# A change to a kernel

A Trainium2 kernel in Tile. Each change is traced through the code before it is run; then its result is given, and at the end why.

## The inputs

From the reference program:

~~~python
kernel_name = 'mk_decoder_postln_d1_seqx_r2_1d0daa'
~~~

The reference program's inputs, by name, type and shape:

~~~text
x: float32 [8, 224, 512]
ctx_768: float32 [8, 750, 384]
L0_attn_norm_w: float32 [512]
L0_attn_Wq: float32 [512, 1024]
L0_attn_Wkv: float32 [512, 2048]
L0_attn_Wo: float32 [1024, 512]
L0_attn_q_gamma: float32 [16, 64]
L0_attn_k_gamma: float32 [16, 64]
L0_xattn_Wq: float32 [512, 1024]
L0_xattn_Wk: float32 [384, 1024]
L0_xattn_Wv: float32 [384, 1024]
L0_xattn_Wo: float32 [1024, 512]
L0_xattn_bo: float32 [512]
L0_ffn_w_gate: float32 [2048, 512]
L0_ffn_w_up: float32 [2048, 512]
L0_ffn_w_down: float32 [512, 2048]
~~~

## The kernel

This version passes the check below.

~~~python
from contextlib import ExitStack
import concourse.bass as bass
import concourse.tile as tile
from concourse import mybir
from concourse._compat import with_exitstack
from concourse.masks import make_identity
F32 = mybir.dt.float32
BF16 = mybir.dt.bfloat16
AF = mybir.ActivationFunctionType
ALU = mybir.AluOpType
AX = mybir.AxisListType
I32 = mybir.dt.int32
PSUM = bass.MemoryType.PSUM
ENGINES = {
    mybir.EngineType.PE,
    mybir.EngineType.DVE,
    mybir.EngineType.Activation,
    mybir.EngineType.Pool,
}
B, S, DIM = 8, 224, 512
SC, CD = 750, 384
HEADS, DH = 16, 64
INNER = HEADS * DH
HID = 2048
P = 128
Q32 = 32
KEYS = ((0, P), (P, S - P))
NT = len(KEYS)
NX = B * S // P
KD = DIM // P
KC = CD // P
NPAIR = HEADS // 2
CT = 125
NCT = SC // CT
HALF = SC // 2
QH = 4
NCHUNK = 4
CHUNK = DIM * HID // P // NCHUNK
PIECE = 1024
SOFTCLAMP = 50.0
SCALE = DH**-0.5
RMS_EPS = 1.1920928955078125e-07
LN_EPS = 1e-5
CLIP = 1e-5
ROUND = 12582912.0
@with_exitstack
def decoder_block(ctx: ExitStack, tc: tile.TileContext, a: dict, out: bass.AP):
    nc = tc.nc
    const = ctx.enter_context(tc.tile_pool(name="const", bufs=1))
    resid = ctx.enter_context(tc.tile_pool(name="resid", bufs=1))
    wpool = ctx.enter_context(tc.tile_pool(name="weights", bufs=4))
    stat = ctx.enter_context(tc.tile_pool(name="stat", bufs=4))
    x = [resid.tile([P, DIM], F32, name=f"x{i}") for i in range(NX)]
    x_in = a["x"].rearrange("b s d -> (b s) d")
    x_out = out.rearrange("b s d -> (b s) d")
    def load_x(i):
        nc.sync.dma_start(out=x[i], in_=x_in[i * P : (i + 1) * P, :])
    def load_w(name, k, n, part=0):
        w = wpool.tile([P, k, n], F32, tag="w", name=name)
        src = a[name][:, part * n : (part + 1) * n].rearrange("(k p) n -> p k n", p=P)
        for c in range(0, n, 512):
            nc.sync.dma_start(out=w[:, :, c : c + 512], in_=src[:, :, c : c + 512])
        return w
    ws = [wpool.tile([P, KD, INNER], F32, tag="w", name=n) for n in ("wq", "wk", "wv")]
    def load_half(j, c, by=KD):
        name, at = (("attn_Wq", 0), ("attn_Wkv", 0), ("attn_Wkv", INNER))[j]
        src = a[name].rearrange("(k p) n -> p k n", p=P)
        at += c * 512
        for k in range(0, KD, by):
            nc.sync.dma_start(
                out=ws[j][:, k : k + by, c * 512 : (c + 1) * 512],
                in_=src[:, k : k + by, at : at + 512],
            )
    norm_w = const.tile([P, KD, 1], F32, name="norm_w")
    nc.sync.dma_start(out=norm_w[:, :, 0], in_=a["norm_w"])
    load_x(0)
    load_x(1)
    load_half(0, 0, 1)
    load_half(1, 0, 2)
    gam = const.tile([P, 2, NPAIR, 1], F32, name="gam")
    nc.sync.dma_start(out=gam[:, 0, :, 0], in_=a["q_gamma"])
    nc.sync.dma_start(out=gam[:, 1, :, 0], in_=a["k_gamma"])
    load_half(2, 0)
    for i in range(2, NX // 2):
        load_x(i)
    for j in range(3):
        load_half(j, 1)
    wq, wk, wv = ws
    for i in range(NX // 2, NX):
        load_x(i)
    wo = load_w("attn_Wo", INNER // P, DIM)
    bo = const.tile([P, DIM], F32, name="bo")
    nc.sync.dma_start(out=bo, in_=a["xattn_bo"].partition_broadcast(P))
    ident = const.tile([P, P], F32, name="ident")
    make_identity(nc, ident)
    ident16 = const.tile([P, P], BF16, name="ident16")
    nc.vector.tensor_copy(ident16, ident)
    ones = const.tile([P, P], F32, name="ones")
    nc.gpsimd.memset(ones, 1.0)
    gscale = const.tile([P, 2, NPAIR, 1], F32, name="gscale")
    def rsqrt(y, v, tag):
        t = stat.tile(list(v.shape), F32, tag=f"rsq{tag}", name="rsq")
        nc.vector.tensor_scalar(
            t.bitcast(I32), v.bitcast(I32), 1, None, ALU.arith_shift_right
        )
        nc.vector.tensor_scalar(
            y.bitcast(I32), t.bitcast(I32), -1, 0x5F3759DF, ALU.mult, ALU.add
        )
        for _ in range(3):
            nc.vector.tensor_tensor(t, y, y, ALU.mult)
            nc.vector.scalar_tensor_tensor(t, t, -0.5, v, ALU.mult, ALU.mult)
            nc.vector.scalar_tensor_tensor(y, t, 1.5, y, ALU.add, ALU.mult)
    def statistics(y, mv, ve):
        st = stat.tile([P, 6], F32, name="ln_st")
        nc.vector.bn_stats(st, y)
        nc.vector.bn_aggr(mv, st)
        nc.vector.tensor_scalar(ve, mv[:, 1:2], LN_EPS, None, ALU.add)
    def layernorm(tiles):
        n = len(tiles)
        mv = stat.tile([P, n, 2], F32, tag=f"ln_mv{n}", name="ln_mv")
        ve = stat.tile([P, n, 1], F32, tag=f"ln_ve{n}", name="ln_ve")
        rs = stat.tile([P, n, 1], F32, tag=f"ln_rs{n}", name="ln_rs")
        for j, i in enumerate(tiles):
            statistics(x[i], mv[:, j, :], ve[:, j, :])
        rsqrt(rs[:, :, 0], ve[:, :, 0], str(n))
        for j, i in enumerate(tiles):
            nc.vector.tensor_scalar(
                x[i], x[i], mv[:, j, 0:1], rs[:, j, :], ALU.subtract, ALU.mult
            )
    def pieces(i):
        at = i * P
        while at < (i + 1) * P:
            b = at // S
            n = min((i + 1) * P, (b + 1) * S) - at
            yield b, at - b * S, at - i * P, n
            at += n
    needs = [
        range(-(-S * b // P), -(-S * (b + 1) // P)) for b in range(B)
    ]
    completes = [range(S * b // P, S * (b + 1) // P) for b in range(B)]
    def key_pieces(i):
        for b, c, at, n in pieces(i):
            while n:
                kt = c // P
                row = c % P
                m = min([n, P - row] + [64 if s == 64 else 32 for s in (row, at) if s])
                yield b, kt, row, at, m
                c, at, n = c + m, at + m, n - m
    def project_out(ps, oT, w, i, name, pairs=(0, NPAIR), mm=None):
        if pairs[0] == 0:
            mm = ps.tile([P, DIM], F32, tag="mm", name=name)
        c = i * P % (2 * S)
        n = min(P, 2 * S - c)
        for k in range(*pairs):
            for at, row, m in ((c, 0, n), (0, n, P - n)):
                if m:
                    nc.tensor.matmul(
                        mm[row : row + m, :],
                        lhsT=oT[:, k, at : at + m],
                        rhs=w[:, k, :],
                        start=(k == 0),
                        stop=(k == NPAIR - 1),
                    )
        return mm
    with tc.tile_pool(name="a_sb", bufs=2) as sb, tc.tile_pool(
        name="a_mm", bufs=4, space=PSUM
    ) as ps_mm, tc.tile_pool(name="a_sc", bufs=1, space=PSUM) as ps_sc, tc.tile_pool(
        name="a_ov", bufs=2, space=PSUM
    ) as ps_ov, tc.manual_schedule(engines=ENGINES):
        xnT = {}
        rms = stat.tile([P, NX], F32, name="rms", bufs=1)
        rms_rs = stat.tile([P, NX], F32, name="rms_rs", bufs=1)
        qkT, v, raw, norms, outs = {}, {}, {}, {}, {}
        def square(i):
            sq = sb.tile([P, DIM], F32, tag="sq_h", name="sq")
            nc.scalar.activation(sq, x[i], AF.Square, accum_out=rms[:, i : i + 1])
        def rms_norms(i0, i1):
            r = rms[:, i0:i1]
            nc.vector.tensor_scalar(r, r, 1.0 / DIM, RMS_EPS, ALU.mult, ALU.add)
            rsqrt(rms_rs[:, i0:i1], r, f"rms{i0}")
        def transpose_xn(i):
            tr = ps_mm.tile([P, KD, P], F32, tag="mm", name="tr_x")
            for k in range(KD):
                nc.tensor.transpose(tr[:, k, :], x[i][:, k * P : (k + 1) * P], ident)
            xnT[i] = sb.tile([P, KD, P], F32, name="xnT", bufs=4)
            nc.vector.tensor_tensor(
                xnT[i], tr, norm_w.to_broadcast([P, KD, P]), ALU.mult
            )
        def project_qk(i, which, c):
            mm = ps_mm.tile([P, 512], F32, tag="mm", name="mm_qk")
            for k in range(KD):
                nc.tensor.matmul(
                    mm,
                    lhsT=xnT[i][:, k, :],
                    rhs=(wq, wk)[which][:, k, c * 512 : (c + 1) * 512],
                    start=(k == 0),
                    stop=(k == KD - 1),
                )
            if which == 0:
                norms[i, c] = stat.tile([P, HEADS, 1], F32, name="h_ss")
            hs = norms[i, c][:, :, 0]
            qk = sb.tile([P, 512], F32, name="qk", bufs=4)
            raw[i, which, c] = qk
            nc.scalar.activation(qk, mm, AF.Identity, scale=rms_rs[:, i : i + 1])
            sq = sb.tile([P, 512], F32, tag="sq_h", name="sq_h")
            nc.gpsimd.tensor_tensor(sq, qk, qk, ALU.mult)
            nc.vector.tensor_reduce(
                hs[:, which * 8 : (which + 1) * 8],
                sq.rearrange("p (h d) -> p h d", d=DH), AX.X, ALU.add,
            )
            if which == 1:
                nc.vector.tensor_scalar(hs, hs, 1e-24, None, ALU.max)
                hr = stat.tile([P, HEADS, 1], F32, name="h_rs")
                rsqrt(hr[:, :, 0], hs, "h")
                for g in range(2):
                    part = raw[i, g, c].rearrange("p (h d) -> p h d", d=DH)
                    nc.vector.tensor_tensor(
                        part, part,
                        hr[:, g * 8 : (g + 1) * 8, :].to_broadcast([P, 8, DH]),
                        ALU.mult,
                    )
        def transpose_qk(i, which, g):
            qk = raw.pop((i, which, g))
            tr = ps_mm.tile([P, 4, P], F32, tag="mm", name="tr_qk")
            for j in range(4):
                nc.tensor.transpose(tr[:, j, :], qk[:, j * P : (j + 1) * P], ident)
            for b, c, at, n in pieces(i):
                if (b, which) not in qkT:
                    qkT[b, which] = sb.tile(
                        [P, NPAIR, S], F32, name=("qT", "kT")[which], bufs=3
                    )
                nc.vector.tensor_tensor(
                    qkT[b, which][:, 4 * g : 4 * g + 4, c : c + n],
                    tr[:, :, at : at + n],
                    gscale[:, which, 4 * g : 4 * g + 4, :].to_broadcast([P, 4, n]),
                    ALU.mult,
                )
        def project_v(i, c):
            mm = ps_mm.tile([P, 512], F32, tag="mm", name="mm_v")
            for k in range(KD):
                nc.tensor.matmul(
                    mm,
                    lhsT=xnT[i][:, k, :],
                    rhs=wv[:, k, c * 512 : (c + 1) * 512],
                    start=(k == 0),
                    stop=(k == KD - 1),
                )
            for b, kt, row, at, n in key_pieces(i):
                if (b, c) not in v:
                    v[b, c] = sb.tile([P, NT, 512], F32, name="v", bufs=5)
                nc.scalar.activation(
                    v[b, c][row : row + n, kt, :], mm[at : at + n, :], AF.Identity,
                    scale=rms_rs[at : at + n, i : i + 1],
                )
        def self_finish(i, part=0, parts=1):
            pairs = (part * NPAIR // parts, (part + 1) * NPAIR // parts)
            outs[i] = mm = project_out(
                ps_mm, oT, wo, i, "mm_o", pairs, outs.get(i)
            )
            if part == parts - 1:
                nc.vector.tensor_tensor(x[i], mm, x[i], ALU.add)
                due.append(i)
        def self_scores(b, hp):
            qT, kT = qkT[b, 0], qkT[b, 1]
            sc = ps_sc.tile([P, 2, 512], F32, name="sc_a")
            sc = sc[:, :, 0 : NT * S].rearrange("p j (t q) -> p j t q", t=NT)
            pr = sb.tile([P, 2, NT, S], F32, name="pr")
            for kt, (k0, n) in enumerate(KEYS):
                for j in range(2):
                    h0 = j * DH
                    nc.tensor.matmul(
                        sc[:n, j, kt, :],
                        lhsT=kT[h0 : h0 + DH, hp, k0 : k0 + n],
                        rhs=qT[h0 : h0 + DH, hp, :],
                        start=True,
                        stop=True,
                    )
            for kt, (_, n) in enumerate(KEYS):
                nc.scalar.activation(
                    pr[:n, :, kt], sc[:n, :, kt], AF.Tanh, scale=1.0 / SOFTCLAMP
                )
            for kt, (_, n) in enumerate(KEYS):
                nc.scalar.activation(
                    pr[:n, :, kt], pr[:n, :, kt], AF.Exp, scale=SOFTCLAMP * SCALE
                )
            psum = sb.tile([P, 2, S], F32, name="asm", bufs=1)
            n = KEYS[1][1]
            nc.gpsimd.tensor_copy(psum[n:], pr[n:, :, 0])
            nc.gpsimd.tensor_tensor(psum[:n], pr[:n, :, 0], pr[:n, :, 1], ALU.add)
            return pr, psum
        def self_values(b, hp, pr, psum):
            ov = ps_ov.tile([P, 2, 256], F32, name="ov_a")
            vt = v[b, hp // 4]
            for kt, (_, n) in enumerate(KEYS):
                for j in range(2):
                    h0, c = j * DH, (2 * hp + j) % 8 * DH
                    nc.tensor.matmul(
                        ov[h0 : h0 + DH, 0, :S],
                        lhsT=vt[:n, kt, c : c + DH],
                        rhs=pr[:n, j, kt, :],
                        start=(kt == 0),
                        stop=(kt == NT - 1),
                    )
            for j in range(2):
                h0 = j * DH
                nc.tensor.matmul(
                    ov[h0 : h0 + DH, 1, :S],
                    lhsT=ones[:, :DH],
                    rhs=psum[:, j, :],
                    start=True,
                    stop=True,
                )
            rc = sb.tile([P, S], F32, name="rc_a", bufs=1)
            nc.vector.reciprocal(rc, ov[:, 1, :S])
            c = b % 2 * S
            nc.vector.tensor_tensor(oT[:, hp, c : c + S], ov[:, 0, :S], rc, ALU.mult)
        def block(h):
            b, c = divmod(h, 2)
            tiles = list(needs[b])
            jobs = [(8, project_qk, i, which, c) for i in tiles for which in range(2)]
            vals = [(8, project_v, i, c) for i in tiles]
            turned = [(1, transpose_qk, i, which, c) for i in tiles for which in range(2)]
            ahead = []
            if c == 1 and b + 1 < B:
                ahead = [(1, transpose_xn, i) for i in needs[b + 1]]
            if len(tiles) == 2:
                return jobs + turned[:2] + vals[:1] + ahead + vals[1:] + turned[2:]
            return jobs + vals[:1] + ahead + vals[1:] + turned
        slots = [[] for _ in range(B * NPAIR)]
        for h in range(1, 2 * B):
            jobs = block(h)
            total, at = sum(j[0] for j in jobs), 0
            for j in jobs:
                n = 4 * h - 5 + 4 * (2 * at + j[0]) // (2 * total)
                slots[max(n, 0)].append(j)
                at += j[0]
        for b in range(1, B):
            done = completes[b - 1]
            slots[b * NPAIR][1:1] = [(16, self_finish, done[0])]
            if b == B - 1:
                for part in range(4):
                    slots[b * NPAIR + 4 + part].append(
                        (4, self_finish, done[1], part, 4)
                    )
            elif len(done) > 1:
                slots[b * NPAIR + 4].append((16, self_finish, done[1]))
        for i in needs[0]:
            transpose_xn(i)
        for i in needs[0]:
            square(i)
        rms_norms(0, 2)
        nc.vector.tensor_scalar(gscale, gam, 1.0, DH**0.5, ALU.add, ALU.mult)
        squares = list(range(2, NX))
        for n, (_, f, *args) in enumerate(block(0)):
            f(*args)
            if n < 4:
                for _ in range((1, 1, 2, 1)[n]):
                    square(squares.pop(0))
        rms_norms(2, NX // 2)
        oT = sb.tile([P, NPAIR, 2 * S], F32, name="oT", bufs=1)
        last, due = None, []
        for n, jobs in enumerate(slots):
            b, hp = divmod(n, NPAIR)
            got = self_scores(b, hp)
            if last:
                self_values(*last)
            last = (b, hp, *got)
            norm, due = due, []
            for _, f, *args in jobs:
                f(*args)
            if n >= 5 and squares:
                square(squares.pop(0))
                if not squares:
                    rms_norms(NX // 2, NX)
            for i in norm:
                layernorm([i])
            if n == (B - 1) * NPAIR + 4:
                xwk = load_w("xattn_Wk", KC, INNER)
                xwq = load_w("xattn_Wq", KD, INNER)
                xwv = load_w("xattn_Wv", KC, INNER)
        self_values(*last)
        for i in completes[B - 1]:
            self_finish(i)
        layernorm(due)
    wmean = const.tile([P, 3], F32, name="wmean")
    wscale = const.tile([P, 3], F32, name="wscale")
    parts = const.tile([P, 3, NCHUNK], F32, name="w_parts")
    dram = ctx.enter_context(tc.tile_pool(name="dram", bufs=1, space=bass.MemoryType.DRAM))
    ternary = [dram.tile([P, NCHUNK, CHUNK], BF16, name=f"tern{i}") for i in range(3)]
    wdeq = const.tile([P, 3], F32, name="wdeq")
    rounder = const.tile([P, 1], F32, name="rounder")
    nc.vector.memset(rounder, ROUND)
    unrounder = const.tile([P, 1], F32, name="unrounder")
    nc.vector.memset(unrounder, -ROUND)
    ln_mv = const.tile([P, NX, 2], F32, name="ln_mvs")
    ln_ve = const.tile([P, NX, 1], F32, name="ln_ves")
    ln_rs = const.tile([P, NX, 1], F32, name="ln_rss")
    x_mx = const.tile([P, NX, 1], F32, name="x_mx")
    x_qs = const.tile([P, NX, 1], F32, name="x_qs")
    x_deq = const.tile([P, NX, 2], F32, name="x_deq")
    quant = ctx.enter_context(tc.tile_pool(name="quant", bufs=1, reuse_waits="tile"))
    xqTs = {}
    def roots(i0, i1):
        rsqrt(ln_rs[:, i0:i1, 0], ln_ve[:, i0:i1, 0], f"c{i0}")
    def normalise_x(i):
        nc.vector.tensor_scalar(
            x[i], x[i], ln_mv[:, i, 0:1], ln_rs[:, i, :], ALU.subtract, ALU.mult
        )
        nc.vector.tensor_reduce(
            x_mx[:, i, :], x[i], AX.X, ALU.max, apply_absolute_value=True
        )
    def row_scale(qs, mx):
        nc.vector.tensor_scalar(mx, mx, CLIP, None, ALU.max)
        nc.vector.reciprocal(qs, mx)
        nc.vector.tensor_scalar(qs, qs, 127.0, None, ALU.mult)
    def row_scales(i0, i1):
        mx = x_mx[:, i0:i1, 0]
        row_scale(x_qs[:, i0:i1, 0], mx)
        for j in range(2):
            nc.vector.tensor_scalar(
                x_deq[:, i0:i1, j], mx, wdeq[:, j : j + 1], None, ALU.mult
            )
    def quantise_x(i):
        r = quant.tile([P, DIM], F32, name="xq_r")
        nc.scalar.activation(r, x[i], AF.Identity, bias=rounder, scale=x_qs[:, i, :])
        q = quant.tile([P, DIM], BF16, name="xq_q")
        nc.scalar.activation(q, r, AF.Identity, bias=unrounder)
        xqTs[i] = quant.tile([P, KD, P], BF16, name="xqT", bufs=3)
        nc.sync.dma_start_transpose(out=xqTs[i], in_=q)
    with tc.tile_pool(name="c_sb", bufs=2, reuse_waits="tile") as sb, tc.tile_pool(
        name="c_mm", bufs=7, space=PSUM, reuse_waits="tile"
    ) as ps_mm, tc.tile_pool(
        name="c_ov", bufs=1, space=PSUM, reuse_waits="tile"
    ) as ps_ov, tc.manual_schedule(engines=ENGINES):
        def load_context(b):
            cT = sb.tile([P, KC, SC], F32, name="cT", bufs=1)
            nc.sync.dma_start(
                out=cT, in_=a["ctxT"][b].rearrange("(k p) s -> p k s", p=P)
            )
            return cT
        cT = load_context(0)
        xwo = load_w("xattn_Wo", INNER // P, DIM)
        stage = sb.tile([P, 2, CHUNK], F32, name="w_stage", bufs=1)
        oT = sb.tile([P, NPAIR, 2 * S], F32, name="coT", bufs=1)
        mx = sb.tile([P, 2, S], F32, name="cmx", bufs=1)
        nc.vector.memset(mx, -3.0e38)
        xT = {}
        def stage_chunk(i, c, s):
            name = ("w_gateT", "w_upT", "w_downT")[i]
            kk = (HID // P if i == 2 else KD) // NCHUNK
            nc.sync.dma_start(
                out=stage[:, s, :].rearrange("p (k n) -> p k n", k=kk),
                in_=a[name].rearrange("(k p) n -> p k n", p=P)[:, c * kk : (c + 1) * kk, :],
            )
        def weight_sum(i, c, s):
            nc.scalar.activation(
                stage[:, s, :], stage[:, s, :], AF.Abs, accum_out=parts[:, i, c : c + 1]
            )
        def weight_means():
            tot = ps_mm.tile([P, 3, NCHUNK], F32, tag="mm", name="w_tot")
            nc.tensor.matmul(
                tot.rearrange("p i c -> p (i c)"),
                lhsT=ones,
                rhs=parts.rearrange("p i c -> p (i c)"),
                start=True,
                stop=True,
            )
            nc.vector.tensor_reduce(wmean, tot, AX.X, ALU.add)
            nc.vector.tensor_scalar(
                wmean, wmean, 1.0 / (DIM * HID), CLIP, ALU.mult, ALU.max
            )
            nc.vector.reciprocal(wscale, wmean)
            nc.vector.tensor_scalar(wdeq, wmean, 1.0 / 127.0, None, ALU.mult)
        def weight_round(i, c, s, h):
            piece = stage[:, s, h * PIECE : (h + 1) * PIECE]
            nc.scalar.activation(
                piece, piece, AF.Identity, bias=rounder, scale=wscale[:, i : i + 1]
            )
            return lambda: nc.vector.tensor_scalar(
                piece, piece, ROUND - 1.0, ROUND + 1.0, ALU.max, ALU.min
            )
        def weight_store(i, c, s, h):
            piece = stage[:, s, h * PIECE : (h + 1) * PIECE]
            w = sb.tile([P, PIECE], BF16, name="w_t", bufs=1)
            nc.scalar.activation(w, piece, AF.Identity, bias=unrounder)
            nc.sync.dma_start(
                out=ternary[i][:, c, h * PIECE : (h + 1) * PIECE], in_=w
            )
        def load_ternary(i, k, n):
            w = wpool.tile([P, k, n], BF16, tag="w", name=f"ternary{i}")
            nc.sync.dma_start(
                out=w.rearrange("p k n -> p (k n)"),
                in_=ternary[i].rearrange("p c n -> p (c n)"),
            )
            return w
        def weight_steps():
            chunks = [(i, c) for i in range(3) for c in range(NCHUNK)]
            stage_chunk(*chunks[0], 0)
            for n, (i, c) in enumerate(chunks):
                yield
                if n + 1 < len(chunks):
                    stage_chunk(*chunks[n + 1], (n + 1) % 2)
                weight_sum(i, c, n % 2)
            yield
            stage_chunk(*chunks[0], 0)
            weight_means()
            before = None
            for n, (i, c) in enumerate(chunks):
                for h in range(CHUNK // PIECE):
                    yield
                    if before:
                        weight_store(*before)
                    if h == 0 and n + 1 < len(chunks):
                        stage_chunk(*chunks[n + 1], (n + 1) % 2)
                    before = (i, c, n % 2, h)
                    late.append(weight_round(*before))
            yield
            weight_store(*before)
        def transpose_x(b):
            for i in needs[b]:
                tr = ps_mm.tile([P, KD, P], F32, tag="mm", name="tr_x1")
                for k in range(KD):
                    nc.tensor.transpose(
                        tr[:, k, :], x[i][:, k * P : (k + 1) * P], ident
                    )
                for pb, c, at, n in pieces(i):
                    if pb not in xT:
                        xT[pb] = sb.tile([P, KD, S], F32, name="xT")
                    nc.scalar.copy(xT[pb][:, :, c : c + n], tr[:, :, at : at + n])
        VN = QH * DH
        def values(cT, g, v, half):
            for c0, n in ((3 * half, 2), (3 * half + 2, 1)):
                mm = ps_mm.tile([CT, 2, VN], F32, tag="mm", name="mm_v")
                for i in range(n):
                    c = c0 + i
                    for k in range(KC):
                        nc.tensor.matmul(
                            mm[:, i, :],
                            lhsT=cT[:, k, c * CT : (c + 1) * CT],
                            rhs=xwv[:, k, g * VN : (g + 1) * VN],
                            start=(k == 0),
                            stop=(k == KC - 1),
                        )
                nc.scalar.copy(v[:, c0 : c0 + n, :], mm[:, 0:n, :])
        def keys(cT, hp, kT, c):
            mm = ps_mm.tile([P, HALF], F32, tag="mm", name="mm_k")
            for k in range(KC):
                nc.tensor.matmul(
                    mm,
                    lhsT=xwk[:, k, hp * P : (hp + 1) * P],
                    rhs=cT[:, k, c * HALF : (c + 1) * HALF],
                    start=(k == 0),
                    stop=(k == KC - 1),
                )
            nc.scalar.copy(kT[:, c * HALF : (c + 1) * HALF], mm)
        def queries(xT, hp):
            qT = sb.tile([P, S], F32, name="cqT")
            mm = ps_mm.tile([P, S], F32, tag="mm", name="mm_q")
            for k in range(KD):
                nc.tensor.matmul(
                    mm,
                    lhsT=xwq[:, k, hp * P : (hp + 1) * P],
                    rhs=xT[:, k, :],
                    start=(k == 0),
                    stop=(k == KD - 1),
                )
            nc.vector.tensor_scalar(qT, mm, SCALE, None, ALU.mult)
            return qT
        def scores(kT, qT):
            pT = sb.tile([CT, 2, NCT, S], F32, name="cpT")
            m2 = sb.tile([CT, 2, 2, S], F32, name="cm2", bufs=1)
            for c2 in range(NCT // 2):
                sc = [
                    ps_mm.tile([CT, 2, S], F32, tag="mm", name=f"sc_c{j}")
                    for j in range(2)
                ]
                for i in range(2):
                    ct = 2 * c2 + i
                    for j in range(2):
                        h0 = j * DH
                        nc.tensor.matmul(
                            sc[j][:, i, :],
                            lhsT=kT[h0 : h0 + DH, ct * CT : (ct + 1) * CT],
                            rhs=qT[h0 : h0 + DH, :],
                            start=True,
                            stop=True,
                        )
                for j in range(2):
                    nc.scalar.copy(pT[:, j, 2 * c2 : 2 * c2 + 2, :], sc[j])
                    if c2 > 0:
                        nc.vector.tensor_tensor(
                            m2[:, j], sc[j], pT[:, j, 0:2, :] if c2 == 1 else m2[:, j],
                            ALU.max,
                        )
            nc.vector.tensor_tensor(
                mx[:CT], m2[:, :, 0, :], m2[:, :, 1, :], ALU.max
            )
            return pT
        QB = 2 * S // Q32
        def maxima():
            quarter = sb.tile([P, QB], F32, name="mx_r", bufs=1)
            nc.vector.tensor_reduce(
                quarter, mx.rearrange("p j (b c) -> p (j b) c", c=Q32), AX.X, ALU.max,
                apply_transpose=True,
            )
            side = sb.tile([Q32, QB, P // Q32], F32, name="mx_s", bufs=1)
            neg = sb.tile([P, QB, 2], F32, name="mx_n", bufs=1)
            for g in range(P // Q32):
                nc.vector.tensor_copy(
                    side[:, :, g], quarter[g * Q32 : (g + 1) * Q32, :]
                )
            nc.vector.tensor_reduce(
                neg[:Q32, :, 0], side, AX.X, ALU.max, negate=True
            )
            for g in range(1, P // Q32):
                nc.vector.tensor_copy(
                    neg[g * Q32 : (g + 1) * Q32, :, 0], neg[:Q32, :, 0]
                )
            nm = ps_mm.tile([P, 2, S], F32, tag="mm", name="mx_b")
            nc.vector.transpose(
                nm.rearrange("p j q -> p (j q)"), neg[:, :, 0:1].to_broadcast([P, QB, Q32])
            )
            return nm
        def exponentials(pT, nm):
            psum = sb.tile([CT, 2, S], F32, name="csm")
            for j in range(2):
                nc.vector.tensor_tensor(
                    pT[:, j],
                    pT[:, j],
                    nm[:CT, j]
                    .rearrange("p (o q) -> p o q", o=1)
                    .to_broadcast([CT, NCT, S]),
                    ALU.add,
                )
                nc.scalar.activation(pT[:, j], pT[:, j], AF.Exp)
                half = sb.tile([CT, NCT // 2, S], F32, name="csh", bufs=1)
                nc.gpsimd.tensor_tensor(half, pT[:, j, 0:3], pT[:, j, 3:6], ALU.add)
                nc.gpsimd.tensor_tensor(psum[:, j], half[:, 0], half[:, 1], ALU.add)
                nc.gpsimd.tensor_tensor(psum[:, j], psum[:, j], half[:, 2], ALU.add)
            return psum
        def weighted(hp, pT, psum, v):
            ov = ps_ov.tile([P, 2, 256], F32, name="ov_c")
            for ct in range(NCT):
                for j in range(2):
                    h0, hq = j * DH, (2 * hp + j) % QH
                    nc.tensor.matmul(
                        ov[h0 : h0 + DH, 0, :S],
                        lhsT=v[:, ct, hq * DH : (hq + 1) * DH],
                        rhs=pT[:, j, ct, :],
                        start=(ct == 0),
                        stop=(ct == NCT - 1),
                    )
            for j in range(2):
                h0 = j * DH
                nc.tensor.matmul(
                    ov[h0 : h0 + DH, 1, :S],
                    lhsT=ones[:CT, :DH],
                    rhs=psum[:, j, :],
                    start=True,
                    stop=True,
                )
            return ov
        def normalise(b, hp, ov):
            rc = sb.tile([P, S], F32, name="rc_c", bufs=1)
            nc.vector.reciprocal(rc, ov[:, 1, :S])
            c = b % 2 * S
            nc.vector.tensor_tensor(oT[:, hp, c : c + S], ov[:, 0, :S], rc, ALU.mult)
        def cross_project(i, k0, k1):
            outs[i] = project_out(
                ps_mm, oT, xwo, i, "mm_co", (k0, k1), outs.get(i)
            )
        def cross_add(i):
            nc.gpsimd.tensor_tensor(x[i], x[i], bo, ALU.add)
            nc.vector.tensor_tensor(x[i], outs.pop(i), x[i], ALU.add)
            statistics(x[i], ln_mv[:, i, :], ln_ve[:, i, :])
        def cross_finish(i):
            cross_project(i, 0, NPAIR)
            cross_add(i)
        norm_at = {}
        for n, i0, i1 in ((4 * NPAIR + 2, 0, 7), (7 * NPAIR + 1, 7, NX - 3)):
            norm_at[n] = (roots, i0, i1)
            for i in range(i0, i1):
                norm_at[n + 1 + i - i0] = (normalise_x, i)
            norm_at[n + 1 + i1 - i0] = (row_scales, i0, i1)
        norm_at[6 * NPAIR] = (quantise_x, 0)
        norm_at[6 * NPAIR + 1] = (quantise_x, 1)
        units = [(b, hp) for b in range(B) for hp in range(NPAIR)]
        steps = weight_steps()
        kq, vs, outs = {}, {}, {}
        late = []
        def half_values(n):
            g = (n + 1) // 2
            if g < len(units) // 2:
                if (n + 1) % 2 == 0:
                    vs[g] = sb.tile([CT, NCT, VN], F32, name="cv")
                values(cT, g % (NPAIR // 2), vs[g], (n + 1) % 2)
        END_U = len(units) - 1
        for n in range(-1, len(units)):
            if n >= 0:
                b, hp = units[n]
                pT = scores(*kq.pop(n))
                nm = maxima()
                norm = norm_at.get(n)
                if norm is None or norm[0] is not roots:
                    next(steps, None)
            if n >= 1:
                ov = weighted(units[n - 1][1], *got, vs[(n - 1) // 2])
            if n < END_U:
                nb, nhp = units[n + 1]
                if nhp == 0:
                    transpose_x(nb)
                kT = sb.tile([P, SC], F32, name="ckT")
                keys(cT, nhp, kT, 0)
            if n >= 0:
                got = (pT, exponentials(pT, nm))
            if n < END_U:
                keys(cT, nhp, kT, 1)
                kq[n + 1] = (kT, queries(xT[nb], nhp))
            if n >= 1:
                normalise(*units[n - 1], ov)
            if n < END_U:
                half_values(n)
                if nhp == NPAIR - 1 and nb + 1 < B:
                    cT = load_context(nb + 1)
            for f in late:
                f()
            late.clear()
            if n >= 0 and norm is not None:
                norm[0](*norm[1:])
            if n >= 1 and units[n - 1][1] == NPAIR - 1:
                for i in completes[units[n - 1][0]]:
                    if i != NX - 3:
                        cross_finish(i)
            if n == END_U - 1:
                wg = load_ternary(0, KD, HID)
                wu = load_ternary(1, KD, HID)
                wd = load_ternary(2, HID // P, DIM)
        cross_finish(NX - 3)
        cross_project(NX - 2, 0, NPAIR - 1)
        ov = weighted(units[END_U][1], *got, vs[END_U // 2])
        normalise(*units[END_U], ov)
        cross_project(NX - 1, 0, NPAIR - 1)
        for i in (NX - 2, NX - 1):
            cross_project(i, NPAIR - 1, NPAIR)
            cross_add(i)
    with tc.tile_pool(name="f_sb", bufs=2, reuse_waits="tile") as sb, tc.tile_pool(
        name="f_mm", bufs=6, space=PSUM, reuse_waits="tile"
    ) as ps_mm, tc.tile_pool(
        name="f_dn", bufs=2, space=PSUM, reuse_waits="tile"
    ) as ps_dn, tc.manual_schedule(engines=ENGINES):
        hs, mhs, hqs, dns, deqs = {}, {}, {}, {}, {}
        NC = HID // 512
        END = NX - 1
        def gate_up(i, c):
            if c == 0:
                hs[i] = sb.tile([P, HID], F32, name="h")
                mhs[i] = stat.tile([P, NC], F32, name="mh_c")
            cols = slice(c * 512, (c + 1) * 512)
            acc = []
            for w in (wg, wu):
                mm = ps_mm.tile([P, 512], F32, tag="mm", name="mm_f")
                for k in range(KD):
                    nc.tensor.matmul(
                        mm,
                        lhsT=xqTs[i][:, k, :],
                        rhs=w[:, k, cols],
                        start=(k == 0),
                        stop=(k == KD - 1),
                    )
                acc.append(mm)
            gate = sb.tile([P, 512], F32, name="gate", bufs=3)
            nc.scalar.activation(gate, acc[0], AF.Silu, scale=x_deq[:, i, 0:1])
            nc.vector.scalar_tensor_tensor(
                hs[i][:, cols], acc[1], x_deq[:, i, 1:2], gate, ALU.mult, ALU.mult
            )
            if i == END:
                nc.vector.tensor_reduce(
                    mhs[i][:, c : c + 1], hs[i][:, cols], AX.X, ALU.max,
                    apply_absolute_value=True,
                )
        def scale_h(i):
            mh = stat.tile([P, 1], F32, name="mh")
            nc.vector.tensor_reduce(
                mh, mhs[i] if i == END else hs[i], AX.X, ALU.max,
                apply_absolute_value=True,
            )
            qs = stat.tile([P, 1], F32, name="qs")
            row_scale(qs, mh)
            deq = stat.tile([P, 1], F32, name="deq2", bufs=6)
            nc.vector.tensor_scalar(deq, wdeq[:, 2:3], mh, None, ALU.mult)
            deqs[i] = qs, deq
        HALF_H = HID // 2
        def round_h(i):
            h, (qs, _) = hs[i], deqs[i]
            q = hqs[i] = sb.tile([P, HID], BF16, name="hq_q")
            for part in (slice(0, HALF_H), slice(HALF_H, HID)):
                nc.scalar.activation(
                    h[:, part], h[:, part], AF.Identity, bias=rounder, scale=qs
                )
            nc.gpsimd.tensor_scalar(
                q[:, 0:512], h[:, 0:512], ROUND, 127.0, ALU.subtract, ALU.min
            )
            nc.scalar.activation(
                q[:, 512:HALF_H], h[:, 512:HALF_H], AF.Identity, bias=unrounder
            )
        def quantise_h(i):
            h, q = hs.pop(i), hqs[i]
            nc.vector.tensor_scalar(
                q[:, HALF_H:], h[:, HALF_H:], ROUND, 127.0, ALU.subtract, ALU.min
            )
            hqT = sb.tile([P, HID // P, P], BF16, name="hqT", bufs=4)
            nc.sync.dma_start_transpose(out=hqT, in_=q)
            hqs[i] = hqT
        def quantise_end():
            h, (qs, _) = hs[END], deqs[END]
            q = hqs[END] = sb.tile([P, HID], BF16, name="hq_q")
            nc.scalar.activation(
                h[:, HALF_H:], h[:, HALF_H:], AF.Identity, bias=rounder, scale=qs
            )
            nc.vector.tensor_scalar(
                h[:, :HALF_H], h[:, :HALF_H], qs, ROUND, ALU.mult, ALU.add
            )
            for part in (slice(0, HALF_H), slice(HALF_H, HID)):
                nc.vector.tensor_scalar(
                    q[:, part], h[:, part], ROUND, 127.0, ALU.subtract, ALU.min
                )
        def transpose_end():
            q = hqs[END]
            hqs[END] = hqT = sb.tile([P, HID // P, P], BF16, name="hqT", bufs=4)
            for g in range(2):
                tr = ps_mm.tile([P, 8, P], BF16, tag="mm", name="tr_hq")
                for j in range(8):
                    k = 8 * g + j
                    nc.tensor.transpose(tr[:, j, :], q[:, k * P : (k + 1) * P], ident16)
                nc.scalar.copy(hqT[:, 8 * g : 8 * g + 8, :], tr)
        def contract(i):
            hqT = hqs.pop(i)
            dns[i] = ps_dn.tile([P, DIM], F32, name="dn")
            for k in range(HID // P):
                nc.tensor.matmul(
                    dns[i],
                    lhsT=hqT[:, k, :],
                    rhs=wd[:, k, :],
                    start=(k == 0),
                    stop=(k == HID // P - 1),
                )
        groups = ((0, 6), (6, 9), (9, 12), (12, NX))
        ready = []
        def add(i):
            _, deq = deqs.pop(i)
            nc.vector.scalar_tensor_tensor(
                x[i], dns.pop(i), deq, x[i], ALU.mult, ALU.add
            )
            statistics(x[i], ln_mv[:, i, :], ln_ve[:, i, :])
            for i0, i1 in groups:
                if i == i1 - 1:
                    roots(i0, i1)
                    ready.extend(range(i0, i1))
        def store(eng, n):
            for i in ready[:n]:
                eng.tensor_scalar(
                    x[i], x[i], ln_mv[:, i, 0:1], ln_rs[:, i, :], ALU.subtract, ALU.mult
                )
                nc.sync.dma_start(out=x_out[i * P : (i + 1) * P, :], in_=x[i])
            del ready[:n]
        LAG = 3
        for i in range(NX):
            for c in range(NC):
                gate_up(i, c)
                if c == 0 and i + 2 < NX:
                    quantise_x(i + 2)
                if c == 1 and i - LAG - 1 >= 0:
                    add(i - LAG - 1)
                if c == 2 and i >= 1:
                    round_h(i - 1)
                    quantise_h(i - 1)
                    store(nc.gpsimd, 3 if i > 10 else 2)
            scale_h(i)
            if i - LAG >= 0:
                contract(i - LAG)
            if i == 1:
                roots(NX - 3, NX)
            if i == 2:
                for t in range(NX - 3, NX):
                    normalise_x(t)
                row_scales(NX - 3, NX)
        quantise_end()
        contract(NX - 3)
        add(NX - 4)
        transpose_end()
        contract(NX - 2)
        add(NX - 3)
        store(nc.vector, 3)
        contract(END)
        add(NX - 2)
        add(END)
        store(nc.vector, 2)
def kernel(
    x, ctx_768, L0_attn_norm_w, L0_attn_Wq, L0_attn_Wkv, L0_attn_Wo, L0_attn_q_gamma,
    L0_attn_k_gamma, L0_xattn_Wq, L0_xattn_Wk, L0_xattn_Wv, L0_xattn_Wo, L0_xattn_bo,
    L0_ffn_w_gate, L0_ffn_w_up, L0_ffn_w_down,
):
    import numpy as np
    import concourse.bacc as bacc
    from concourse.bass_utils import run_bass_kernel_spmd
    def by_partition(v):
        return np.asarray(v).reshape(-1, P).T
    arrays = {
        "x": x,
        "ctxT": np.asarray(ctx_768).transpose(0, 2, 1),
        "norm_w": by_partition(L0_attn_norm_w),
        "attn_Wq": L0_attn_Wq,
        "attn_Wkv": L0_attn_Wkv,
        "attn_Wo": L0_attn_Wo,
        "q_gamma": by_partition(L0_attn_q_gamma),
        "k_gamma": by_partition(L0_attn_k_gamma),
        "xattn_Wq": L0_xattn_Wq,
        "xattn_Wk": L0_xattn_Wk,
        "xattn_Wv": L0_xattn_Wv,
        "xattn_Wo": L0_xattn_Wo,
        "xattn_bo": L0_xattn_bo,
        "w_gateT": np.asarray(L0_ffn_w_gate).T,
        "w_upT": np.asarray(L0_ffn_w_up).T,
        "w_downT": np.asarray(L0_ffn_w_down).T,
    }
    arrays = {n: np.ascontiguousarray(v) for n, v in arrays.items()}
    nc = bacc.Bacc("TRN2", target_bir_lowering=False, num_devices=1)
    aps = {
        n: nc.dram_tensor(n, v.shape, mybir.dt.from_np(v.dtype), kind="ExternalInput").ap()
        for n, v in arrays.items()
    }
    out = nc.dram_tensor("out", (B, S, DIM), F32, kind="ExternalOutput").ap()
    with tile.TileContext(nc) as tc:
        decoder_block(tc, aps, out)
    r = run_bass_kernel_spmd(nc, [arrays], core_ids=[0])
    return r.results[0]["out"]
~~~

## The check

Each version is built for the chip and then run in the instruction-level simulator with its race detector on. The run must end, and the outputs must be finite and agree with the reference within bounds. A version can fail by a data race, a semaphore race, a deadlock, NaN or inf, wrong values, a read of memory that it has not written, or a refusal by the build. The simulator fills memory that was never written with NaN and refuses most reads of bytes that still belong to an earlier tile. Tile gives a tile its slot at its first write; tiles of one tag take their slots in the order in which the code first writes them, while other ready work may be reordered; a deadlock over slots is found when the kernel is built. The race detector takes semaphore waits and drains, with what follows from them, as order. Queue order serves between TensorE's matmuls and transposes, except in the row-tile case below; on another engine it does not order a compute instruction's write after an earlier compute instruction's read, whatever the distance. It also counts as data races, when nothing orders them, two engines on one PSUM bank and 32-partition quadrant, reads included; two matmuls from different row tiles of one tiling mode into one bank and quadrant; and two Pool instructions in which different Q7 cores both read or both write the same 16 partitions, the cores being counted from each operand's start partition. A wait on an engine's compute instruction covers its earlier compute instructions. Most reads of SBUF or PSUM bytes last written under another tensor's name are refused, padding included.

## Change 1, to the kernel above

~~~diff
--- before.py
+++ after.py
@@ -444,6 +444,8 @@
         oT = sb.tile([P, NPAIR, 2 * S], F32, name="coT", bufs=1)
         mx = sb.tile([P, 2, S], F32, name="cmx", bufs=1)
         nc.vector.memset(mx, -3.0e38)
+        csm = sb.tile([P, 2, S], F32, name="csm", bufs=1)
+        nc.vector.memset(csm, 0.0)
         xT = {}
         def stage_chunk(i, c, s):
             name = ("w_gateT", "w_upT", "w_downT")[i]
@@ -596,33 +598,52 @@
                 mx[:CT], m2[:, :, 0, :], m2[:, :, 1, :], ALU.max
             )
             return pT
-        QB = 2 * S // Q32
-        def maxima():
-            quarter = sb.tile([P, QB], F32, name="mx_r", bufs=1)
-            nc.vector.tensor_reduce(
-                quarter, mx.rearrange("p j (b c) -> p (j b) c", c=Q32), AX.X, ALU.max,
-                apply_transpose=True,
-            )
-            side = sb.tile([Q32, QB, P // Q32], F32, name="mx_s", bufs=1)
-            neg = sb.tile([P, QB, 2], F32, name="mx_n", bufs=1)
+        NB = S // Q32
+        def across(first, last):
+            kinds = slice(1 if last else 0, 1 if first else 2)
+            quarter = sb.tile([P, 2, 2 * NB], F32, name="mx_r", bufs=1)
+            for k, y, op in ((0, mx, ALU.max), (1, csm, ALU.add))[kinds]:
+                nc.vector.tensor_reduce(
+                    quarter[:, k], y.rearrange("p j (b c) -> p (j b) c", c=Q32), AX.X, op,
+                    apply_transpose=True,
+                )
+            side = sb.tile([Q32, 2, 2 * NB, P // Q32], F32, name="mx_s", bufs=1)
             for g in range(P // Q32):
                 nc.vector.tensor_copy(
-                    side[:, :, g], quarter[g * Q32 : (g + 1) * Q32, :]
-                )
-            nc.vector.tensor_reduce(
-                neg[:Q32, :, 0], side, AX.X, ALU.max, negate=True
-            )
+                    side[:, kinds, :, g], quarter[g * Q32 : (g + 1) * Q32, kinds]
+                )
+            res = sb.tile([P, 4, NB, 1], F32, name="mx_n")
+            if not last:
+                nc.vector.tensor_reduce(
+                    res[:Q32, 1:3, :, 0].rearrange("p j b -> p (j b)"), side[:, 0], AX.X,
+                    ALU.max, negate=True,
+                )
+            if not first:
+                tot = sb.tile([Q32, 2, NB], F32, name="mx_t", bufs=1)
+                nc.vector.tensor_reduce(
+                    tot.rearrange("p j b -> p (j b)"), side[:, 1], AX.X, ALU.add
+                )
+                nc.vector.reciprocal(res[:Q32, 0:4:3, :, 0], tot)
             for g in range(1, P // Q32):
+                lo, hi = (0, 3) if g == 1 else (1, 4)
+                if first:
+                    lo, hi = 1, 3
+                elif last:
+                    lo, hi = (0, 1) if g == 1 else (3, 4)
+                own = slice(lo, hi)
                 nc.vector.tensor_copy(
-                    neg[g * Q32 : (g + 1) * Q32, :, 0], neg[:Q32, :, 0]
-                )
+                    res[g * Q32 : (g + 1) * Q32, own, :, 0], res[:Q32, own, :, 0]
+                )
+            return res
+        def negated_maxima(res):
             nm = ps_mm.tile([P, 2, S], F32, tag="mm", name="mx_b")
             nc.vector.transpose(
-                nm.rearrange("p j q -> p (j q)"), neg[:, :, 0:1].to_broadcast([P, QB, Q32])
+                nm.rearrange("p j q -> p (j q)"),
+                res[:, 1:3].rearrange("p j b o -> p (j b) o").to_broadcast([P, 2 * NB, Q32]),
             )
             return nm
         def exponentials(pT, nm):
-            psum = sb.tile([CT, 2, S], F32, name="csm")
+            psum = csm[:CT]
             for j in range(2):
                 nc.vector.tensor_tensor(
                     pT[:, j],
@@ -637,34 +658,28 @@
                 nc.gpsimd.tensor_tensor(half, pT[:, j, 0:3], pT[:, j, 3:6], ALU.add)
                 nc.gpsimd.tensor_tensor(psum[:, j], half[:, 0], half[:, 1], ALU.add)
                 nc.gpsimd.tensor_tensor(psum[:, j], psum[:, j], half[:, 2], ALU.add)
-            return psum
-        def weighted(hp, pT, psum, v):
-            ov = ps_ov.tile([P, 2, 256], F32, name="ov_c")
+        def weighted(hp, pT, v):
+            ov = ps_ov.tile([P, S], F32, name="ov_c")
             for ct in range(NCT):
                 for j in range(2):
                     h0, hq = j * DH, (2 * hp + j) % QH
                     nc.tensor.matmul(
-                        ov[h0 : h0 + DH, 0, :S],
+                        ov[h0 : h0 + DH, :],
                         lhsT=v[:, ct, hq * DH : (hq + 1) * DH],
                         rhs=pT[:, j, ct, :],
                         start=(ct == 0),
                         stop=(ct == NCT - 1),
                     )
+            return ov
+        def normalise(b, hp, ov, res):
+            rc = sb.tile([P, S], F32, name="rc_c", bufs=1)
             for j in range(2):
-                h0 = j * DH
-                nc.tensor.matmul(
-                    ov[h0 : h0 + DH, 1, :S],
-                    lhsT=ones[:CT, :DH],
-                    rhs=psum[:, j, :],
-                    start=True,
-                    stop=True,
-                )
-            return ov
-        def normalise(b, hp, ov):
-            rc = sb.tile([P, S], F32, name="rc_c", bufs=1)
-            nc.vector.reciprocal(rc, ov[:, 1, :S])
+                half = slice(j * DH, (j + 1) * DH)
+                nc.vector.transpose(
+                    rc[half], res[half, 3 * j].to_broadcast([DH, NB, Q32])
+                )
             c = b % 2 * S
-            nc.vector.tensor_tensor(oT[:, hp, c : c + S], ov[:, 0, :S], rc, ALU.mult)
+            nc.vector.tensor_tensor(oT[:, hp, c : c + S], ov, rc, ALU.mult)
         def cross_project(i, k0, k1):
             outs[i] = project_out(
                 ps_mm, oT, xwo, i, "mm_co", (k0, k1), outs.get(i)
@@ -699,12 +714,13 @@
             if n >= 0:
                 b, hp = units[n]
                 pT = scores(*kq.pop(n))
-                nm = maxima()
+                res = across(n == 0, False)
+                nm = negated_maxima(res)
                 norm = norm_at.get(n)
                 if norm is None or norm[0] is not roots:
                     next(steps, None)
             if n >= 1:
-                ov = weighted(units[n - 1][1], *got, vs[(n - 1) // 2])
+                ov = weighted(units[n - 1][1], got, vs[(n - 1) // 2])
             if n < END_U:
                 nb, nhp = units[n + 1]
                 if nhp == 0:
@@ -712,12 +728,13 @@
                 kT = sb.tile([P, SC], F32, name="ckT")
                 keys(cT, nhp, kT, 0)
             if n >= 0:
-                got = (pT, exponentials(pT, nm))
+                exponentials(pT, nm)
+                got = pT
             if n < END_U:
                 keys(cT, nhp, kT, 1)
                 kq[n + 1] = (kT, queries(xT[nb], nhp))
             if n >= 1:
-                normalise(*units[n - 1], ov)
+                normalise(*units[n - 1], ov, res)
             if n < END_U:
                 half_values(n)
                 if nhp == NPAIR - 1 and nb + 1 < B:
@@ -737,8 +754,8 @@
                 wd = load_ternary(2, HID // P, DIM)
         cross_finish(NX - 3)
         cross_project(NX - 2, 0, NPAIR - 1)
-        ov = weighted(units[END_U][1], *got, vs[END_U // 2])
-        normalise(*units[END_U], ov)
+        ov = weighted(units[END_U][1], got, vs[END_U // 2])
+        normalise(*units[END_U], ov, across(False, True))
         cross_project(NX - 1, 0, NPAIR - 1)
         for i in (NX - 2, NX - 1):
             cross_project(i, NPAIR - 1, NPAIR)
~~~

### Trace

1. Hunks, in order.
- H1: new SBUF tile `csm` [128, 2, 224] fp32, `bufs=1`, zeroed by a VectorE memset; it replaces the [125, 2, 224] `csm` with two slots.
- H2: `maxima` becomes `across(first, last)` and `negated_maxima`; `mx_r` is [128, 2, 14], `mx_s` [32, 2, 14, 4], `mx_n` [128, 4, 7, 1] with two slots, new `mx_t` [32, 2, 7]; `nm` stays a PSUM tile of tag `mm`; `exponentials` writes `csm[:CT]`.
- H3: `ov_c` shrinks to [128, 224]; the `ones` matmuls go; `rc_c` is filled by two `nc.vector.transpose` calls from `res`.
- H4 to H6: call sites in the loop and the tail.

2. Which unit's sums are in `csm` when `across` reads it? Trip n writes, in code order: `scores`, `across`, `weighted` of n-1, `exponentials` of n, `normalise` of n-1. Trip 0: `first`, `csm` not read; `exponentials` writes sums of unit 0. Trip 1: `across` reduces sums of unit 0, then `exponentials` overwrites them with unit 1, and `normalise(*units[0], ov, res)` uses the `res` of trip 1. Trip 63 normalises unit 62 likewise. The tail calls `across(False, True)` after the sums of unit 63. The GpSimd overwrite follows the VectorE read on the same tile, and Tile sets that wait. The pairing is right on every trip.

3. Rows 125 to 127. `tensor_reduce` reads all 128 partitions of `csm`; GpSimd writes only `csm[:CT]`. `nc.vector.memset(csm, 0.0)` writes the other three under the same name before trip 1, and zero adds nothing to the sum. Each `psum[:, j]` is first overwritten by `half[:, 0] + half[:, 1]`, so nothing accumulates across units. The Pool operands all start at partition 0, so each Q7 core keeps its own 16 partitions.

4. `kinds`. First: `slice(0, 1)`, max only. Middle: `slice(0, 2)`. Last: `slice(1, 2)`, sum only. The tuple slice writes `quarter[:, k]` for the same k that `quarter[..., kinds]` reads. `side[:, 0]` is read when `not last` and `side[:, 1]` when `not first`, each written in that same call. No unwritten half of `mx_r` or `mx_s` is read.

5. Layout. The transposed reduce gives `quarter[32g+c, k, (j b)]` as the reduction over partitions 32g..32g+31 at query 32b+c of head j. `side` gathers the four g, and `tot[c, j, b]` is the full sum over 125 rows. `res[:Q32, 0:4:3, :, 0]` names slots 0 and 3, shape [32, 2, 7] as `tot`, so head 0's reciprocal lands in slot 0 and head 1's in slot 3. Slots 1 and 2 hold the negated maxima; j steps 7 elements and b steps 1, so `(j b)` merges. The sums contain exp(0) = 1 for the maximum key, so the reciprocal is finite.

6. Written slots of `res` per quadrant.
- Middle trip: quadrant 0 has 0..3; quadrant 1 gets 0..2; quadrants 2 and 3 get 1..3.
- `negated_maxima` reads slots 1, 2 on all four quadrants: written.
- `normalise` reads slot 0 on partitions 0..63 (quadrants 0, 1) and slot 3 on 64..127 (quadrants 2, 3): written.
- Trip 0: slots 1, 2 everywhere; `normalise` is not called, as it needs n >= 1.
- Tail: quadrant 0 has 0 and 3, quadrant 1 gets 0, quadrants 2 and 3 get 3; only these are read.
Every read is covered, and each copy's source slots exist in quadrant 0.

7. The transposes in `normalise`. `res[half, 3 * j]` is [64, 7, 1], broadcast to [64, 7, 32], 224 elements against `rc[half]` [64, 224]. The Trainium skill, "VectorE: DVE Perf Modes", states that this transpose works on independent 32×32 blocks. Block b on a quadrant has in[p, c] = 1/sum(query 32b+p), so out[p', 32b+c'] = 1/sum(query 32b+c') for all p'. Partitions 0..63 of `ov` belong to head 0 (`h0 = 0`) and 64..127 to head 1, matching slots 0 and 3. Input and output start on the same partition, 0 or 64, with 64 partitions, a multiple of 32; both are SBUF fp32. The lines of the builder that check the ranks of the two operands are not printed; the element counts and block shapes agree.

8. PSUM. `ov` is 224 × 4 = 896 bytes, padded to one bank, so the pools still take 7 + 1 banks. The two groups start at ct = 0 on partitions 0..63 and 64..127. The Trainium skill, "PSUM — Partial Sum Buffer", states that the first matmul of a group clears written-bits only over its bank and the quadrants it writes, so head 1's start leaves head 0's bits alone. All these matmuls read from partition 0, one row tile. The removed `ones` matmuls took with them TensorE's wait on the GpSimd sums; the consumer is now the VectorE reduce, which reads `csm` as a tracked tile. The final multiply has one PSUM input, `ov`, and reads only the 224 written columns.

9. Slots and cycles. `mx_r`, `mx_s`, `mx_t` are written and consumed inside one call on VectorE. `res` of trip n is last read in `normalise` of the same trip and has two slots. `ov_c` with one slot is freed by `normalise` in trip n before `weighted` in trip n+1. A new edge makes `across` of trip n wait for GpSimd sums of trip n-1, which depend on VectorE adds and ScalarE exps written earlier in code. GpSimd's write in trip n waits for the reduce written earlier in trip n. All edges point backward in code order, so no cycle forms. In the tail `across(False, True)` is evaluated before `normalise` runs and needs no PSUM slot.

10. VectorE neighbours. The new multi-input instruction is the multiply of `ov` (PSUM) and `rc` (SBUF), both from partition 0. The quadrant copies have one input each, so none has two SBUF inputs in different quadrants. `tensor_reduce` with add accumulates in fp32 into fp32.

11. Space per partition. Old: `csm` 2 × 1792 = 3584, `mx_r` 56, `mx_s` 224, `mx_n` 112, total 3976 bytes. New: 1792 + 112 + 448 + 2 × 112 + 56 = 2632 bytes. The pool shrinks.

12. Weighing. No unwritten read, race, slot cycle or layout error was found. The riskiest new accesses are the reads of the partly written `res`, closed by `lo, hi = (0, 3) if g == 1 else (1, 4)` and its `last` form, and the 128-partition read of `csm`, closed by `nc.vector.memset(csm, 0.0)`. A residual risk lies in the builder's operand checks on the 64-partition transpose and the transposed add reduce. The forecast is a pass.

Verdict before the run: it passes the check (chance of passing: 80 in 100).

### Result

The version passed the check. It also gave the right result on a Trainium2 chip.

## Why change 1 passed

A near version read memory that it had not written, or went out of bounds:

~~~text
RuntimeError: Attempt to read data for sbuf tensor mx_n_11452 (id: 1366) accessed memory that's potentially conflicting with
  - mx_n_11250 (line 615, id: 1344)
~~~

From that version to this one:

~~~diff
--- before.py
+++ after.py
@@ -626,5 +626,10 @@
                 nc.vector.reciprocal(res[:Q32, 0:4:3, :, 0], tot)
             for g in range(1, P // Q32):
-                own = slice(1 if first or g > 1 else 0, 3 if first or g == 1 else 4)
+                lo, hi = (0, 3) if g == 1 else (1, 4)
+                if first:
+                    lo, hi = 1, 3
+                elif last:
+                    lo, hi = (0, 1) if g == 1 else (3, 4)
+                own = slice(lo, hi)
                 nc.vector.tensor_copy(
                     res[g * Q32 : (g + 1) * Q32, own, :, 0], res[:Q32, own, :, 0]
~~~

The weak place is `res` (`mx_n`), which each call of `across` fills only in part. With `last` true, `if not last:` skips the maxima, so quadrant 0 receives only slots 0 and 3, from `nc.vector.reciprocal(res[:Q32, 0:4:3, :, 0], tot)`. The quadrant copies may read only those. `lo, hi = (0, 1) if g == 1 else (3, 4)` does that: slot 0 to quadrant 1, slot 3 to quadrants 2 and 3, which is what `res[half, 3 * j]` reads.

The near version had no `last` case. Its slice gave 0..2 for g = 1 and 1..3 for g = 2, 3, so the tail call read slots 1 and 2 of a tile that had not written them. With two slots under that name, those bytes still belonged to an earlier `mx_n` tile. The message names two `mx_n` tiles, `mx_n_11452` and `mx_n_11250`; it names no instruction, so the reader is likely the tail's g = 1 copy. On first and middle trips both versions give the same slices, and the max reduce writes slots 1 and 2 beforehand.

The rule comes from the check and its message: most reads of an earlier tile's bytes are refused, this one included. The copied stale slots are never consumed, so a chip would likely not be harmed (not run).

The trace in hindsight. Step 6 decided it: it listed the written slots of `res` per quadrant for the first, middle and tail calls and checked each copy's source in quadrant 0, the very read that the near version got wrong. Step 12 named the same lines.

Step 7 rested on unprinted builder checks for the 64-partition `nc.vector.transpose`, and step 5 assumed the layout of the reduce with `apply_transpose=True` under add. The build accepted both, and the correct chip result settles those layouts for these shapes. Steps 2, 8 and 9 rested on Tile setting the waits on `csm`; the race detector reported nothing.

To carry over. When a helper gains first or last modes that skip some writes into a rotating tile, list for each mode the slices written and compare them with every read, including copies whose extra columns nobody uses.
